# A change to a kernel

A Trainium2 kernel in raw Bass. Each change is traced through the code before it is run; then its result is given, and at the end why.

## The kernel

This version passes the check below. Parts that the changes do not touch are left out, as marked.

~~~python
import math
from contextlib import ExitStack
import numpy as np
import concourse.bass as bass
from concourse import mybir
P = 128
ALU = mybir.AluOpType
ACT = mybir.ActivationFunctionType
F32 = mybir.dt.float32
FR = mybir.dt.float32r
BF16 = mybir.dt.bfloat16
I32 = mybir.dt.int32
U32 = mybir.dt.uint32
AX_X = mybir.AxisListType.X
MAGIC = 1.5 * 2.0 ** 23
EPS = 1e-5
class Turn:
    def __init__(self, i, c, u=2):
        self.i, self.c, self.u = i, c, u
    def plus(self, d):
        return Turn(self.i, self.c + d, self.u)
    def times(self, m, d=0):
        return self.i * (self.u * m) + (self.c * m + d)
    @property
    def n(self):
        return self.times(1)
    def slot(self, ring):
        return self.c % ring
    def round(self, ring):
        return self.i * (self.u // ring) + self.c // ring
    @property
    def par(self):
        return self.slot(2)
    @property
    def half(self):
        return self.round(2)
    def n_from(self, first):
        return not isinstance(self.i, int) or self.n >= first
    def within(self, end):
        return not isinstance(self.i, int) or 0 <= self.n < end
def xattn_ffn_kernel(nc, x, ctx_in, pos, Wq, Wkv, Wout, bout, Wg, W1, W2, W3, out):
    B, N, D = x.shape
    CD = ctx_in.shape[2]
    E, H, _ = W1.shape
    TOKENS = B * N
    T = TOKENS // P
    KC = D // P
# ... lines 48 to 51 left out
    TR = 4
    SCALE = float(np.float32(1.0) / np.sqrt(np.float32(HD)))
    H2 = 64
    HP = P + H2
    RC = TOKENS + P
    NBLK = 2 * TOKENS // P + E - 1
    SPARE = E - 1
# ... lines 59 to 64 stand in the diff
    out_rows = out.rearrange("b n d -> (b n) d")
    pos_rows = pos.rearrange("b n c -> (b n) c").rearrange("(t p) c -> p t c", p=P)
    routed = nc.dram_tensor("routed_rows", (E * RC + SPARE * P, RW), F32, kind="Internal").ap()
    results = nc.dram_tensor("result_rows", (2 * TOKENS, D), F32, kind="Internal").ap()
    with ExitStack() as es:
        def sb(name, shape, dt=F32):
            return es.enter_context(nc.sbuf_tensor(name, shape, dt))
        def sem(name):
            return es.enter_context(nc.semaphore(name))
        ps_s = es.enter_context(nc.psum_tensor("logit_banks", [P, RG * 512], F32))
        ps_qkv = es.enter_context(nc.psum_tensor("qkv_banks", [P, 1024], F32))
        ps_nd = es.enter_context(nc.psum_tensor("bank6", [P, 512], F32))
        ps_tr = es.enter_context(nc.psum_tensor("bank7", [P, 512], F32))
        banks = [ps_s[:, n * 512:(n + 1) * 512] for n in range(RG)] + [ps_qkv[:, 0:512], ps_qkv[:, 512:1024],
# ... lines 79 to 84 stand in the diff
        x_sb = sb("x_sb", [P, 2, D])
        ctx_sb = sb("ctx_sb", [P, 2, CD])
# ... lines 87 to 96 left out
        negmax = sb("negmax", [P, 2, HEADS])
        mT = sb("mT", [HEADS, 2, P])
# ... lines 99 to 105 stand in the diff
        top8 = sb("top8", [P, T, 8])
        idx8 = sb("idx8", [P, 8], U32)
        onehot = sb("onehot", [P, 2, E])
        chosen = sb("chosen", [P, E], BF16)
        seen = sb("seen", [P, E], BF16)
        place = sb("place", [P, E])
        place2 = sb("place2", [P, 2, E])
        slots = sb("slots", [P, TR, 2], I32)
        ident = sb("ident", [P, P])
        tri = sb("tri", [P, P], BF16)
        ones_bf = sb("ones_bf", [P, P], BF16)
        mask32 = sb("mask32", [P, 32])
        mask = sb("mask", [P, GH])
# ... lines 119 to 126 stand in the diff
        iota_ei = sb("iota_ei", [P, E], I32)
        region = sb("region", [P, E])
# ... lines 129 to 136 stand in the diff
        wout_sb = sb("wout_sb", [P, KC, D + E])
        wg_raw = sb("wg_raw", [E, D])
        wg_sum = sb("wg_sum", [E, 1])
# ... lines 140 to 174 stand in the diff
            late = early("late", [P, 6144])
            mid = early("mid", [P, 4096])
            xT = early("xT", [P, TR, 3 * P])
        pT = late[:, 0:2048]
        vst = late[:, 2048:4096].rearrange("p (t v c) -> p t v c", t=2, c=32)
        qm = late[:, 4096:6144].rearrange("p (t c b h k) -> p t c b h k", t=2, c=KC, b=2, h=GH)
# ... lines 181 to 184 left out
        ms = mid[:, 2048:3072]
        rope_b, rot = mid[:, 3072:3584], mid[:, 3584:4096]
        w12_lo = sb("w12_lo", [P, E, KC, 2 * H], FR)
        w3_lo = sb("w3_lo", [P, E, D], FR)
        x_hi = sb("x_hi", [P, 2, D], FR)
# ... lines 190 to 195 stand in the diff
        w_in = sem("w_in")
        wf1_in = sem("wf1_in")
        wf2_in = sem("wf2_in")
# ... lines 199 to 202 left out
        dve_const = sem("dve_const")
        dve_step = sem("dve_step")
        rope_tables = sem("rope_tables")
        wt_done = sem("wt_done")
# ... lines 207 to 215 left out
        s_done, max_done, mT_done, mT_sb, ms_in, st_done, exp_done, pv_done = (
            sem(s) for s in ("s_done", "max_done", "mT_done", "mT_sb", "ms_in", "st_done", "exp_done", "pv_done"))
# ... lines 218 to 223 left out
        top_done, rank_done, rank_read, slot_done = (
            sem(s) for s in ("top_done", "rank_done", "rank_read", "slot_done"))
        route_step = sem("route_step")
# ... lines 227 to 234 stand in the diff
            sem(s) for s in ("bT_done", "bT_sb", "h_done", "silu_done", "gated_done", "hT_done", "hT_sb",
                             "y_done", "y_copied"))
        y_out = [sem(f"y_out{n}") for n in range(RB)]
        dest_done = sem("dest_done")
        wdiff_done, wexp_done, wtop_done = sem("wdiff_done"), sem("wexp_done"), sem("wtop_done")
        wg_done, wg_sb = sem("wg_done"), sem("wg_sb")
# ... lines 241 to 247 stand in the diff
        NWB = NWT - 10
        wt_banks = [banks[0], banks[1], banks[2], banks[3]]
# ... lines 250 to 257 stand in the diff
                return 1, n // KC, n % KC
            if n < E * KC + E:
# ... lines 260 to 262 left out
        def weight_copy(n):
            kind, e, c = weight_bank(n)
            ps = wt_banks[n % 4]
            if kind == 3:
                rest = w3_hi[H2:P, e, 1, :]
                return (w3_hi[:, e].rearrange("p c d -> p (c d)"), ps[:, 0:2 * D],
                        [(w3_lo[:, e], ps[:, 0:D], w3_hi[:, e, 0, :]), (rest, ps[H2:P, D:2 * D], rest)])
            first = 0 if kind == 1 else H
# ... lines 271 to 282 left out
        def apart(eng):
            eng.sem_inc(waits_over, 1)
        def wait_past(eng, semaphore, value):
            if not (isinstance(value, int) and value <= 0):
                eng.wait_ge(semaphore, value)
        def pipeline(body):
            def do(stage, t, *args):
                if t.within(T):
                    stage(t, *args)
            for c in range(-6, T + 4):
                body(do, Turn(0, c, TR))
        def blocks(eng, body, after, prepare=None):
            def do(stage, b):
                if b.within(NBLK):
                    stage(b)
            for c in range(NBLK + after):
# ... lines 299 to 311 stand in the diff
            do_banks(range(NWA + 4, NWB))
            stage(Turn(0, 0, RB))
            do_banks(range(NWB, NWB + 4))
            stage(Turn(0, 1, RB))
# ... lines 316 to 321 left out
        def _(sp):
            def load_tile(t):
                wait_past(sp, xb_done, t.n - 1)
                wait_past(sp, xT_done, t.n - 1)
                sp.dma_start(x_sb[:, t.par, :], x_rows[bass.ds(t.times(P), P), :]).then_inc(in_tile[t.par], 16)
                sp.dma_start(ctx_sb[:, t.par, :], ctx_rows[bass.ds(t.times(P), P), :]).then_inc(in_tile[t.par], 16)
            load_tile(Turn(0, 0, TR))
            sp.dma_start(wg_raw[:], Wg).then_inc(wg_in, 16)
            sp.dma_start(wq_raw[:], Wq.rearrange("(c p) n -> p c n", p=P)).then_inc(wqk_in, 16)
            sp.dma_start(wkv_raw[:], Wkv).then_inc(wqk_in, 16)
            sp.dma_start(pos_sb[:], pos_rows).then_inc(pos_in, 16)
            load_tile(Turn(0, 1, TR))
            sp.dma_start(bout_sb[:], bout.rearrange("(a n) -> a n", a=1).broadcast_to([P, D])).then_inc(w_in, 16)
            sp.dma_start(wout_sb[:, :, 0:D], Wout.rearrange("(c p) n -> p c n", p=P)).then_inc(w_in, 16)
            def load_ffn(c):
# ... lines 337 to 349 stand in the diff
            def send_max(t):
                sp.wait_ge(mT_sb, t.n + 1)
                wait_past(sp, st_done, t.times(2))
                for r in range(RG):
                    sp.dma_start(ms[32 * r:32 * r + 1, :].rearrange("a (g n) -> a g n", n=P),
                                 mT[8 * r:8 * r + 8, t.par, :]).then_inc(ms_in, 16)
            def body(do, t):
# ... lines 357 to 359 left out
                if t.c == 2:
# ... lines 361 to 376 stand in the diff
                wait_past(sp, dest_done, b.n - RB + 1)
# ... lines 378 to 399 stand in the diff
            nc.gpsimd.memset(ident[:], 0.0).then_inc(pool_step, 1)
            nc.gpsimd.memset(mask32[:], 1.0).then_inc(pool_step, 1)
            nc.gpsimd.memset(tri[:], 1.0).then_inc(pool_step, 1)
            nc.gpsimd.memset(pad_row[:], 0.0).then_inc(pool_step, 1)
            pool.wait_ge(pool_step, 4)
            nc.gpsimd.affine_select(out=ident[:], in_=ident[:], compare_op=ALU.not_equal, fill=1.0, base=0,
# ... lines 406 to 413 left out
            nc.gpsimd.iota(dest_i[:], [[P, T], [TOKENS, 2]], base=0, channel_multiplier=1).then_inc(pool_const, 1)
            nc.gpsimd.iota(iota_ei[:], [[1, E]], base=0, channel_multiplier=0).then_inc(pool_const, 1)
            nc.gpsimd.iota(jrow_i[:], [[1, NBLK]], base=0, channel_multiplier=0).then_inc(pool_const, 1)
            nc.gpsimd.memset(pad_row[:, D:RW], float(NOWHERE)).then_inc(pool_const, 1)
# ... lines 418 to 469 left out
            def body(do, t):
# ... lines 471 to 497 left out
        def _(dve):
# ... lines 499 to 506 left out
            def rope(t):
# ... lines 508 to 517 left out
                for i in range(2):
# ... lines 519 to 521 left out
                    for x in range(2):
                        ins = V.tensor_tensor(
# ... lines 524 to 569 left out
            def mark_choices(t):
                dve.wait_ge(route_step, t.times(4, 2))
                V.tensor_tensor(onehot[:], iota_e[:].unsqueeze(1).broadcast_to([P, 2, E]),
                                idx8[:, 0:2].unsqueeze(2).broadcast_to([P, 2, E]), ALU.is_equal).then_inc(route_step, 1)
            def join_choices(t):
                dve.wait_ge(route_step, t.times(4, 3))
                wait_past(dve, rank_done, t.n)
                V.tensor_tensor(chosen[:], onehot[:, 0, :], onehot[:, 1, :], ALU.add).then_inc(top_done, 1)
# ... lines 578 to 583 stand in the diff
                dve.wait_ge(rank_read, t.n + 1)
                V.tensor_tensor(place2[:], onehot[:], place[:].unsqueeze(1).broadcast_to([P, 2, E]), ALU.mult)\
                    .then_inc(route_step, 1)
            def set_slots(t):
                dve.wait_ge(route_step, t.times(4, 4))
                wait_past(dve, scattered[t.slot(TR)], t.round(TR) * 32)
                with nc.allow_low_precision(reason="sums of one row number and zeros"):
                    V.tensor_reduce(slots[:, t.slot(TR), :], place2[:], AX_X, ALU.add).then_inc(slot_done, 1)
            steps = [0]
            def step(ins):
# ... lines 594 to 596 left out
            V.memset(ones_row[:], 1.0).then_inc(dve_const, 1)
            V.memset(vst, 0.0).then_inc(dve_const, 1)
# ... lines 599 to 605 stand in the diff
                for h in range(2):
                    ins = V.memset(ones_pair[64 * h:64 * h + 64, par, 16 * h + 8 * par:16 * h + 8 * par + 8], 1.0)
            ins.then_inc(dve_const, 1)
            dve.wait_ge(pool_const, N_POOL_CONST)
            V.tensor_reduce(mask[:], mask32[:].rearrange("p (a h) -> p h a", h=GH), AX_X, ALU.add)\
                .then_inc(dve_const, 1)
            step(V.tensor_copy(iota_e[:], iota_ei[:]))
            V.tensor_scalar(region[:], iota_e[:], float(RC), None, ALU.mult).then_inc(dve_const, 1)
            V.tensor_copy(jrow[:], jrow_i[:]).then_inc(dve_const, 1)
            V.tensor_copy(dest[:], dest_i[:]).then_inc(dve_const, 1)
            def prepare():
# ... lines 617 to 619 left out
                V.tensor_scalar(wg_c[:], wg_raw[:], wg_mean[:, 0:1], None, ALU.add).then_inc(wg_centred, 1)
# ... lines 621 to 648 left out
            def split_weights(which):
                for n in which:
# ... lines 651 to 653 left out
                    for lo, ps, hi in weight_copy(n)[2]:
                        ins = V.tensor_tensor(lo, ps, hi.bitcast(F32), ALU.subtract)
                    ins.then_inc(wt_sb, 1)
            def body(do, t):
# ... lines 658 to 677 left out
                if is_first(t, 5):
# ... lines 679 to 708 stand in the diff
                dve.wait_ge(silu_done, b.n + 1)
                wait_past(dve, hT_done, b.n - 1)
                V.tensor_tensor(gated[:, b.par, 0:H], act_h[:, b.par, :], ps_h[b.par][:, H:2 * H], ALU.mult)
                V.tensor_tensor(gated[:, b.par, HP:HP + H - P], act_h[:, b.par, P:H], ps_h[b.par][:, H + P:2 * H],
                                ALU.mult).then_inc(gated_done, 1)
            def split_hT(b):
                dve.wait_ge(hT_hi, b.n + 1)
                V.tensor_tensor(h_lo[:, b.par].rearrange("p c t -> p (c t)"), ps_hT[b.par][:, 0:2 * P],
                                h_hi[:, b.par].rearrange("p c t -> p (c t)").bitcast(F32), ALU.subtract).then_inc(hT_sb, 1)
# ... lines 718 to 727 stand in the diff
            dve.wait_ge(wtop_done, 1)
            V.reciprocal(wtop[:, 0, :], wsum[:]).then_inc(wtop_done, 1)
# ... lines 730 to 754 stand in the diff
            def copy_xT(t):
                act.wait_ge(xT_done, t.n + 1)
                wait_past(act, v_done, t.n - TR + 1)
                S.activation(xT[:, t.slot(TR)], ps_tr[:, 0:3 * P], ACT.Copy).then_inc(xT_sb, 1)
            def copy_v(t):
                act.wait_ge(v_done, t.n + 1)
                wait_past(act, pv_done, t.times(2, -2))
                for c in range(2):
                    into = vst[64 * c:64 * c + 64, t.par].rearrange("p (j q) c -> p j q c", q=2)
# ... lines 764 to 801 left out
            def copy_weights(which):
                for n in which:
                    act.wait_ge(wt_done, n + 1)
                    hi, ps, _ = weight_copy(n)
# ... lines 806 to 826 left out
            def body(do, t):
# ... lines 828 to 842 left out
                    sines()
# ... lines 844 to 850 stand in the diff
                S.activation(x_hi[:, b.par, :], ps_tr[:, 0:D], ACT.Copy).then_inc(bT_hi, 1)
            def copy_hT(b):
                act.wait_ge(hT_done, b.n + 1)
                wait_past(act, y_done, b.n - 1)
                S.activation(h_hi[:, b.par].rearrange("p c t -> p (c t)"), ps_hT[b.par][:, 0:2 * P], ACT.Copy)\
                    .then_inc(hT_hi, 1)
            def copy_y(b):
                act.wait_ge(y_done, b.n + 1)
                wait_past(act, y_out[b.slot(RB)], b.round(RB) * 16)
                S.activation(y_sb[:, b.slot(RB), :], ps_y[b.par][:, 0:D], ACT.Copy).then_inc(y_copied, 1)
            def silu(b):
                act.wait_ge(h_done, b.n + 1)
                wait_past(act, gated_done, b.n - 1)
                S.activation(act_h[:, b.par, :], ps_h[b.par][:, 0:H], ACT.Silu).then_inc(silu_done, 1)
# ... lines 865 to 869 left out
            last_weights(copy_weights, copy_xbT)
# ... lines 871 to 883 stand in the diff
            def transpose_x(t):
                pe.wait_ge(xn_done, t.n + 1)
                pe.wait_ge(in_tile[t.par], t.half * 32 + 32)
# ... lines 887 to 890 left out
                M.transpose(ps_tr[:, D:D + P], ctx_sb[:, t.par, :], ident[:]).then_inc(xT_done, 1)
# ... lines 892 to 922 left out
            def logits(t):
                pe.wait_ge(km_done, t.times(KC, KC))
                wait_past(pe, exp_done, t.times(2, -2))
                for b in range(2):
                    for c in range(KC):
                        for r in range(RG):
                            rows = slice(32 * r, 32 * r + 32)
# ... lines 930 to 937 left out
            def shifted_logits(t):
                pe.wait_ge(qm_done, t.n + 1)
                pe.wait_ge(max_done, upto2(t.times(2, 4)))
                for b in range(2):
                    for c in range(KC):
                        for r in range(RG):
                            rows = slice(32 * r, 32 * r + 32)
# ... lines 945 to 957 left out
            def attend(t, c):
# ... lines 959 to 977 left out
                ins.then_inc(pv_done, 1)
            def project_out(t):
                pe.wait_ge(norm_done, t.n + 1)
                for c in range(KC):
                    ins = M.matmul(ps_nd[:, 0:D + E], attnT[:, c * P:(c + 1) * P], wout_sb[:, c, :],
                                   start=(c == 0), stop=(c == KC - 1))
                ins.then_inc(out_done, 1)
            def rank(t):
                pe.wait_ge(top_done, t.n + 1)
                wait_past(pe, chosen_done, t.n)
# ... lines 988 to 993 stand in the diff
                transpose_weights(banks_of(t, slot))
            def transpose_weights(which):
                for n in which:
                    kind, e, c = weight_bank(n)
                    if n == 0:
                        pe.wait_ge(exp_done, 2 * T)
                        pe.wait_ge(wf1_in, 32)
                    if n == E * KC:
# ... lines 1002 to 1007 stand in the diff
                    if kind == 3:
                        for d in range(KC):
# ... lines 1010 to 1017 stand in the diff
                pe.wait_ge(wg_centred, 1)
                for c in range(KC):
                    ins = M.transpose(ps_nd[:, c * E:(c + 1) * E], wg_c[:, c * P:(c + 1) * P], ident[0:E, 0:E])
                ins.then_inc(wg_done, 1)
            def make_gate_weights():
                pe.wait_ge(wg_sb, 1)
                pe.wait_ge(w_in, 16 * N_W)
# ... lines 1025 to 1043 left out
            def body(do, t):
# ... lines 1045 to 1067 left out
            pe.wait_ge(chosen_done, T)
            pe.wait_ge(x1_done, T)
            M.matmul(ps_k[:, 0:E], ones_bf[:], seen[:], start=True, stop=True).then_inc(cnt_done, 1)
            def transpose_block(b):
                pe.wait_ge(blk_in[b.slot(RB)], b.round(RB) * 16 + 16)
                wait_past(pe, bT_sb, b.n)
                for c in range(KC):
                    ins = M.transpose(ps_tr[:, c * P:(c + 1) * P], xb[:, b.slot(RB), c * P:(c + 1) * P], ident[:])
                ins.then_inc(bT_done, 1)
            ahead = [pe.alloc_register(f"expert{n}") for n in range(RB + 2)]
# ... lines 1078 to 1083 stand in the diff
            def expert_of(b):
                return experts[b.c - first_known[0]]
# ... lines 1086 to 1095 left out
            def transpose_hidden(b):
# ... lines 1097 to 1099 left out
                M.transpose(ps_hT[b.par][:, P:2 * P], gated[:, b.par, P:HP + H2], ident[:]).then_inc(hT_done, 1)
            def result(b):
# ... lines 1102 to 1104 left out
                main, rest = w3_hi[:, bass.ds(e, 1), 0, :], w3_hi[:, bass.ds(e, 1), 1, :]
                parts = [(h_hi, 0, main), (h_hi, 0, w3_lo[:, bass.ds(e, 1), :]), (h_hi, 1, rest),
                         (h_lo, 0, main), (h_lo, 1, rest)]
                for n, (h, c, w) in enumerate(parts):
                    ins = M.matmul(ps_y[b.par][:, 0:D], h[:, b.par, c, :], w.rearrange("p a d -> p (a d)"),
# ... lines 1110 to 1116 stand in the diff
            def ffn_body(do, b):
                do(hidden, b)
# ... lines 1119 to 1140 left out
~~~

## The check

Each version is built for the chip and then run in the instruction-level simulator with its race detector on. The run must end, and the outputs must be finite and agree with the reference within bounds. A version can fail by a data race, a semaphore race, a deadlock, NaN or inf, wrong values, a read of memory that it has not written, or a refusal by the build. The simulator fills memory that was never written with NaN and refuses most reads of bytes that still belong to an earlier tile.

## Change 1, to the kernel above

~~~diff
--- before.py
+++ after.py
@@ -59,6 +59,11 @@
     NPAIR = T + 6
     RW = D + 1
     NOWHERE = 1 << 20
+    T1 = 20
+    FULL = 2 * T1 - E + 1
+    EARLY = 2 * T1 + E - 1
+    REST = NBLK - FULL
+    UNITS = T // 2
     assert N == 64 and P == 2 * N and T % 8 == 0 and CD == P and D == 2 * P
     x_rows = x.rearrange("b n d -> (b n) d")
     ctx_rows = ctx_in.rearrange("b n d -> (b n) d")
@@ -79,6 +84,7 @@
                                                                        ps_nd, ps_tr]
         ps_q, ps_a, ps_rank = ps_qkv[:, 0:D], ps_qkv[:, D:D + E], ps_qkv[:, D + E:D + 2 * E]
         ps_mT = ps_qkv[0:HEADS, D + 2 * E:D + 2 * E + P]
+        ps_half = ps_qkv[:, D + 2 * E + P:D + 3 * E + P]
         ps_k, ps_v = ps_qkv[:, 512:768], ps_qkv[:, 768:1024]
         xres = sb("xres", [P, T, D])
         exp_i = sb("exp_i", [1, NBLK], I32)
@@ -99,7 +105,6 @@
         ones_row = sb("ones_row", [P, N])
         rden = sb("rden", [P, D])
         attnT = sb("attnT", [P, D])
-        xs = sb("xs", [P, TR, 2, RW])
         gate_x = sb("gate_x", [P, TR + 1, E])
         gate_s = sb("gate_s", [P, E])
         gate_b = sb("gate_b", [P, E])
@@ -119,8 +124,6 @@
         ones_pair = sb("ones_pair", [P, 2, 32])
         bout_sb = sb("bout_sb", [P, D])
         pos_sb = sb("pos_sb", [P, T, 2])
-        ang = sb("ang", [P, 2, T, 2, 2])
-        turns = sb("turns", [P, 2 * T * 4])
         cos_t = sb("cos_t", [P, T, 4])
         sin_t = sb("sin_t", [P, T, 2, 4])
         iota_e = sb("iota_e", [P, E])
@@ -129,8 +132,6 @@
         dest_i = sb("dest_i", [P, T, 2], I32)
         dest = sb("dest", [P, T, 2])
         pad_row = sb("pad_row", [P, RW])
-        wq_raw = sb("wq_raw", [P, KC, D])
-        wkv_raw = sb("wkv_raw", [P, 2 * D])
         wq_p = sb("wq_p", [P, KC, D + E])
         wk_p = sb("wk_p", [P, D])
         wv_p = sb("wv_p", [P, 2, P])
@@ -140,35 +141,54 @@
         wg_mean = sb("wg_mean", [E, 1])
         wg_c = sb("wg_c", [E, D])
         w12a = sb("w12a", [P, E, D])
-        w12b = sb("w12b", [H - P, E, D])
+        w2a = sb("w2a", [P, E, D])
+        w12b = sb("w12b", [P, E, D])
         w12_hi = sb("w12_hi", [P, E, KC, 2 * H], FR)
         w3_raw = sb("w3_raw", [P, KC, E, HP + H2])
         w3_hi = sb("w3_hi", [P, E, 2, D], FR)
-        cntf = sb("cntf", [1, E])
-        nblk = sb("nblk", [1, E])
-        nblk2 = sb("nblk2", [1, E])
-        skip = sb("skip", [1, E])
-        blk_end = sb("blk_end", [1, E])
-        onesrow = sb("onesrow", [1, E])
+        onesrow = sb("onesrow", [1, 2 * E])
         jrow_i = sb("jrow_i", [1, NBLK], I32)
         jrow = sb("jrow", [1, NBLK])
-        ended = w3_raw[0:1].rearrange("p c e h -> p (c e h)")[:, 0:NBLK * E].rearrange("p (n e) -> p n e", e=E)
-        ended_n = w3_raw[0:1].rearrange("p c e h -> p (c e h)")[:, NBLK * E:2 * NBLK * E].rearrange("p (n e) -> p n e", e=E)
-        blk_exp = sb("blk_exp", [1, NBLK])
-        blk_first = sb("blk_first", [1, NBLK])
-        blk_row = sb("blk_row", [1, NBLK])
+        row_i = sb("row_i", [1, NBLK], I32)
+        half_cnt = sb("half_cnt", [1, E])
+        half_up = sb("half_up", [1, E])
+        half_down = sb("half_down", [1, E])
+        full_end = sb("full_end", [1, E + 1])
+        full_cnt = sb("full_cnt", [1, E])
+        full_skip = sb("full_skip", [1, E])
+        full_past = sb("full_past", [1, FULL, E])
+        full_jump = sb("full_jump", [1, FULL, E])
+        full_row = sb("full_row", [1, FULL])
+        full_exp = sb("full_exp", [1, FULL])
+        cntf = sb("cntf", [1, E])
         cnt_i = sb("cnt_i", [1, E], I32)
-        row_i = sb("row_i", [1, NBLK], I32)
+        all_up = sb("all_up", [1, E])
+        seg_cnt = sb("seg_cnt", [1, 2 * E])
+        seg_end = sb("seg_end", [1, 2 * E])
+        seg_from = sb("seg_from", [1, 2 * E + 1])
+        seg_skip = sb("seg_skip", [1, 2 * E])
+        rest_base = sb("rest_base", [1, 1])
+        rest_exp = sb("rest_exp", [1, REST])
+        rest_row = sb("rest_row", [1, REST])
+        spread = w3_raw[0:1].rearrange("p c e h -> p (c e h)")
+        seg_past = spread[:, 0:REST * 2 * E].rearrange("p (n s) -> p n s", s=2 * E)
+        seg_jump = spread[:, REST * 2 * E:2 * REST * 2 * E].rearrange("p (n s) -> p n s", s=2 * E)
         RB = 8
         xb = sb("xb", [P, RB, RW])
-        act_h = sb("act_h", [P, 2, H])
-        gated = sb("gated", [P, 2, HP + H2])
         kqT_third = sb("kqT_third", [P, 512])
         blk_dest = sb("blk_dest", [P, RB], I32)
         wdiff = sb("wdiff", [P, T])
         wexp = sb("wexp", [P, T])
         wsum = sb("wsum", [P, T])
         wtop = sb("wtop", [P, 2, T])
+        with ExitStack() as startup:
+            def first(name, shape):
+                return startup.enter_context(nc.sbuf_tensor(name, shape, F32))
+            wq_raw = first("wq_raw", [P, KC, D])
+            wkv_raw = first("wkv_raw", [P, 2 * D])
+            ang = first("ang", [P, 2, T, 2, 2])
+            turns = first("turns", [P, 2 * T * 4])
+        xs = sb("xs", [P, TR, 2, RW])
         with ExitStack() as attention:
             def early(name, shape):
                 return attention.enter_context(nc.sbuf_tensor(name, shape, F32))
@@ -190,6 +210,8 @@
         x_lo = sb("x_lo", [P, 2, D], FR)
         h_hi = sb("h_hi", [P, 2, 2, P], FR)
         h_lo = sb("h_lo", [P, 2, 2, P], FR)
+        act_h = sb("act_h", [P, 2, H])
+        gated = sb("gated", [P, 2, HP + H2])
         wqk_in = sem("wqk_in")
         wqk_ready = sem("wqk_ready")
         pos_in = sem("pos_in")
@@ -227,8 +249,8 @@
         chosen_done = sem("chosen_done")
         scattered = [sem(f"scattered{n}") for n in range(TR)]
         spare_in = sem("spare_in")
-        cnt_done, cnt_i_done, tab_step, row_done, pad_in, pad2_in = (
-            sem(s) for s in ("cnt_done", "cnt_i_done", "tab_step", "row_done", "pad_in", "pad2_in"))
+        cnt_done, cnt_i_done, tab_step, full_done, rest_done, pad_in = (
+            sem(s) for s in ("cnt_done", "cnt_i_done", "tab_step", "full_done", "rest_done", "pad_in"))
         blk_in = [sem(f"blk_in{n}") for n in range(RB)]
         bT_hi, hT_hi = sem("bT_hi"), sem("hT_hi")
         bT_done, bT_sb, h_done, silu_done, gated_done, hT_done, hT_sb, y_done, y_copied = (
@@ -241,7 +263,7 @@
         y_back = [sem(f"y_back{n}") for n in range(4)]
         half_done, o_done = sem("half_done"), sem("o_done")
         o_stored = [sem(f"o_stored{n}") for n in range(4)]
-        N_POOL_CONST, N_DVE_CONST, N_W = 9, 11, 2
+        N_POOL_CONST, N_DVE_CONST, N_W = 9, 10, 2
         NWT = 2 * E * KC + E
         SLOT_BANKS = (0, 4, 4, 0, 4, 4, 0, 0, 4, 4, 0, 0)
         NWA = sum(SLOT_BANKS)
@@ -250,8 +272,8 @@
         ps_h, ps_y, ps_hT = banks[0:2], banks[2:4], banks[4:6]
         woutT, boutT = late[:, 0:512], late[:, 512:768]
         y_sb = w12a[:, 0:RB, :]
-        y_in = mid[:].rearrange("p (v k a d) -> p v k a d", v=4, k=2, a=2)
-        o_sb = late[:, 0:2048].rearrange("p (v a d) -> p v a d", v=4, a=2)
+        y_in = w3_raw[:].rearrange("p c e h -> p (c e h)").rearrange("p (v k a d) -> p v k a d", v=4, k=2, a=2)
+        o_sb = w12b[:].rearrange("p e d -> p (e d)").rearrange("p (v a d) -> p v a d", v=4, a=2)
         y_half = rope_a[:].rearrange("p (a d) -> p a d", a=2)
         def weight_bank(n):
             if n < E * KC:
@@ -299,13 +321,17 @@
                 if prepare and c > RB and c < NBLK and (c - 2) % RB == 0:
                     prepare(c - 2)
                 body(do, Turn(0, c, RB))
-        def pad_experts(eng, first, padded):
-            eng.wait_ge(cnt_i_done, 1)
+        def unit_at(c):
+            first = EARLY + 10
+            return [v for v in range(T1 // 2) if first + (7 * v) // 5 == c]
+        def pad_experts(eng, first):
             counts = [eng.alloc_register(f"count{first + n}") for n in range(E // 2)]
             eng.load(counts, cnt_i[0:1, first:first + E // 2])
             for n, reg in enumerate(counts):
                 rows = eng.snap(reg, min_val=0, max_val=TOKENS)
-                eng.dma_start(routed[bass.ds(rows + (first + n) * RC, P), :], pad_row[:]).then_inc(padded, 16)
+                eng.dma_start(routed[bass.ds(rows + (first + n) * RC, P), :], pad_row[:]).then_inc(pad_in, 16)
+        def early_in(n, ring):
+            return len(range(n, EARLY, ring))
         def last_weights(do_banks, stage, prepare=lambda: None):
             do_banks(range(NWA, NWA + 4))
             prepare()
@@ -337,13 +363,17 @@
                 if c == 2:
                     sp.dma_start(w12a[:], W1[:, 0:P, :].rearrange("e h d -> h e d")).then_inc(wf1_in, 16)
                 if c == 4:
-                    sp.dma_start(w12b[:], W1[:, P:H, :].rearrange("e h d -> h e d")).then_inc(wf1_in, 16)
+                    sp.dma_start(w12b[0:H - P], W1[:, P:H, :].rearrange("e h d -> h e d")).then_inc(wf1_in, 16)
                 if c in (6, 8):
                     k = (c - 6) // 2
                     sp.dma_start(w3_raw[:, k, :, 0:H], W3[:, k * P:(k + 1) * P, :].rearrange("e p h -> p e h"))\
                         .then_inc(wf3_in, 16)
                     sp.dma_start(w3_raw[:, k, :, HP:HP + H - P],
                                  W3[:, k * P:(k + 1) * P, P:H].rearrange("e p h -> p e h")).then_inc(wf3_in, 16)
+                if c == 18:
+                    sp.dma_start(w2a[:], W2[:, 0:P, :].rearrange("e h d -> h e d")).then_inc(wf2_in, 16)
+                if c == 20:
+                    sp.dma_start(w12b[H2:H2 + H - P], W2[:, P:H, :].rearrange("e h d -> h e d")).then_inc(wf2_in, 16)
                 if 10 <= c < 10 + SPARE:
                     r0 = E * RC + (c - 10) * P
                     sp.dma_start(routed[r0:r0 + P, :], pad_row[:]).then_inc(spare_in, 16)
@@ -361,16 +391,7 @@
                     sp.wait_ge(pool_const, N_POOL_CONST)
                 load_ffn(t.c)
             pipeline(body)
-            sp.wait_ge(wt_done, E * KC)
-            sp.dma_start(w12a[:], W2[:, 0:P, :].rearrange("e h d -> h e d")).then_inc(wf2_in, 16)
-            sp.dma_start(w12b[:], W2[:, P:H, :].rearrange("e h d -> h e d")).then_inc(wf2_in, 16)
-            pad_experts(sp, 0, pad_in)
-            sp.wait_ge(row_done, 1)
-            sp.wait_ge(pad_in, 16 * (E // 2))
-            sp.wait_ge(pad2_in, 16 * (E // 2))
-            sp.wait_ge(spare_in, 16 * SPARE)
-            for par in range(TR):
-                sp.wait_ge(scattered[par], 32 * (T // TR))
+            back = results.rearrange("(k r) d -> k r d", k=2)
             def load_block(b):
                 wait_past(sp, bT_done, b.n - RB + 1)
                 apart(sp)
@@ -378,22 +399,56 @@
                 apart(sp)
                 row = sp.value_load(row_i[0:1, bass.ds(b.n, 1)], min_val=0, max_val=E * RC + (SPARE - 1) * P)
                 sp.dma_start(xb[:, b.slot(RB), :], routed[bass.ds(row, P), :]).then_inc(blk_in[b.slot(RB)], 16)
-            blocks(sp, lambda do, b: do(load_block, b), 0)
+            def load_results(v):
+                wait_past(sp, o_done, 2 * v - 6)
+                for k in range(2):
+                    sp.dma_start(y_in[:, v % 4, k],
+                                 back[k, v * 2 * P:(v + 1) * 2 * P, :].rearrange("(a p) d -> p a d", p=P))\
+                        .then_inc(y_back[v % 4], 16)
+            def store_unit(v):
+                sp.wait_ge(o_done, 2 * v + 2)
+                sp.dma_start(out_rows[v * 2 * P:(v + 1) * 2 * P, :].rearrange("(a p) d -> p a d", p=P), o_sb[:, v % 4])\
+                    .then_inc(o_stored[v % 4], 16)
+            sp.wait_ge(full_done, 1)
+            for par in range(TR):
+                sp.wait_ge(scattered[par], 32 * (T1 // TR))
+            stored = 0
+            for c in range(NBLK):
+                if c == FULL:
+                    sp.wait_ge(rest_done, 1)
+                    sp.wait_ge(pad_in, 16 * E)
+                    sp.wait_ge(spare_in, 16 * SPARE)
+                    for par in range(TR):
+                        sp.wait_ge(scattered[par], 32 * (T // TR))
+                load_block(Turn(0, c, RB))
+                if c == RB:
+                    sp.wait_ge(cnt_i_done, 1)
+                    pad_experts(sp, 0)
+                    pad_experts(sp, E // 2)
+                if c == EARLY + 7:
+                    for n in range(RB):
+                        sp.wait_ge(y_out[n], 16 * early_in(n, RB))
+                    for v in range(4):
+                        load_results(v)
+                for v in unit_at(c - 5):
+                    store_unit(v)
+                    if v + 4 < T1 // 2:
+                        load_results(v + 4)
+                    stored = v + 1
+            for v in range(stored, T1 // 2):
+                store_unit(v)
+                if v + 4 < T1 // 2:
+                    load_results(v + 4)
             for n in range(RB):
-                sp.wait_ge(y_out[n], 16 * ((NBLK - n + RB - 1) // RB))
-            back = results.rearrange("(k r) d -> k r d", k=2)
-            def load_results(i, u):
-                for k in range(2):
-                    r0 = i * (8 * P) + u * 2 * P
-                    sp.dma_start(y_in[:, u, k], back[k, bass.ds(r0, 2 * P), :].rearrange("(a p) d -> p a d", p=P))\
-                        .then_inc(y_back[u], 16)
+                sp.wait_ge(y_out[n], 16 * len(range(n, NBLK, RB)))
+            for v in range(T1 // 2, T1 // 2 + 4):
+                load_results(v)
+            for v in range(T1 // 2, UNITS):
+                store_unit(v)
+                if v + 4 < UNITS:
+                    load_results(v + 4)
             for u in range(4):
-                load_results(0, u)
-            with sp.Fori(1, T // 8) as i:
-                for u in range(4):
-                    sp.wait_ge(o_done, i * 8 + (2 * u - 6))
-                    apart(sp)
-                    load_results(i, u)
+                sp.wait_ge(o_stored[u], 16 * (UNITS // 4))
         @block.gpsimd
         def _(pool):
             nc.gpsimd.memset(minus_half[:], -0.5).then_inc(pool_const, 1)
@@ -578,6 +633,8 @@
             def place_tokens(t):
                 dve.wait_ge(rank_done, t.n + 1)
                 wait_past(dve, chosen_done, t.n)
+                if t.n == T1:
+                    V.tensor_copy(half_cnt[:], ps_half[0:1, :])
                 V.tensor_tensor(place[:], ps_rank, region[:], ALU.add).then_inc(rank_read, 1)
                 V.tensor_tensor(seen[:], seen[:], chosen[:], ALU.add).then_inc(chosen_done, 1)
             def select_places(t):
@@ -599,7 +656,6 @@
             V.memset(seen[:], 0.0).then_inc(dve_const, 1)
             V.memset(w3_raw[:, :, :, H:HP], 0.0)
             V.memset(w3_raw[:, :, :, HP + H - P:], 0.0).then_inc(dve_const, 1)
-            V.memset(gated[:], 0.0).then_inc(dve_const, 1)
             V.memset(ones_bf[:], 1.0).then_inc(dve_const, 1)
             step(V.memset(ones_pair[:], 0.0))
             for par in range(2):
@@ -679,30 +735,79 @@
                     prepare()
                 weights(t, 2)
                 weights(t, 3)
-            pipeline(body)
-            dve.wait_ge(cnt_done, 1)
-            dve.wait_ge(wt_done, E * KC + E)
+                full_blocks(t.c - T1 - 3)
             tabs = [0]
             def tab(ins):
                 tabs[0] += 1
                 ins.then_inc(tab_step, 1)
                 dve.wait_ge(tab_step, tabs[0])
+            def whole(into, count, shift):
+                tab(V.tensor_scalar(into, count, 1.0 / P, shift, ALU.mult, ALU.add))
+                tab(V.tensor_scalar(into, into, MAGIC, None, ALU.add))
+                tab(V.tensor_scalar(into, into, MAGIC, None, ALU.subtract))
+            DOWN, UP = -0.5 + 0.5 / P, (P - 1) / P - 0.5 + 0.5 / P
+            def full_blocks(step):
+                je = [1, FULL, E]
+                ends = full_end[:, 1:E + 1]
+                if step == 0:
+                    V.memset(full_end[:, 0:1], 0.0)
+                    dve.wait_ge(rank_read, T1 + 1)
+                    whole(half_down[:], half_cnt[:], DOWN)
+                if step == 1:
+                    tab(V.tensor_tensor_scan(ends, onesrow[:, 0:E], half_down[:], 0.0, ALU.mult, ALU.add))
+                    tab(V.tensor_scalar(ends, ends, float(FULL), None, ALU.min))
+                    tab(V.tensor_tensor(full_cnt[:], ends, full_end[:, 0:E], ALU.subtract))
+                    tab(V.tensor_scalar(full_skip[:], full_cnt[:], -float(P), float(RC), ALU.mult, ALU.add))
+                if step == 2:
+                    tab(V.tensor_tensor(full_past[:], jrow[:, 0:FULL].unsqueeze(2).broadcast_to(je),
+                                        ends.unsqueeze(1).broadcast_to(je), ALU.is_ge))
+                    tab(V.tensor_tensor(full_jump[:], full_past[:], full_skip[:].unsqueeze(1).broadcast_to(je), ALU.mult))
+                if step == 3:
+                    tab(V.tensor_reduce(full_row[:], full_jump[:], AX_X, ALU.add))
+                    tab(V.scalar_tensor_tensor(full_row[:], jrow[:, 0:FULL], float(P), full_row[:], ALU.mult, ALU.add))
+                    V.tensor_copy(row_i[:, 0:FULL], full_row[:])
+                if step == 4:
+                    tab(V.tensor_reduce(full_exp[:], full_past[:], AX_X, ALU.add))
+                    V.tensor_scalar(exp_i[:, 0:FULL], full_exp[:], float(E - 1), None, ALU.min).then_inc(full_done, 1)
+                if step == 5:
+                    whole(half_up[:], half_cnt[:], UP)
+            def rest_blocks(step):
+                js = [1, REST, 2 * E]
+                if step == 0:
+                    whole(all_up[:], cntf[:], UP)
+                if step == 1:
+                    V.tensor_tensor(seg_cnt[:, 0:E], half_up[:], full_cnt[:], ALU.subtract)
+                    tab(V.tensor_tensor(seg_cnt[:, E:2 * E], all_up[:], half_up[:], ALU.subtract))
+                    V.scalar_tensor_tensor(seg_from[:, 0:E], full_cnt[:], float(P), region[0:1, :], ALU.mult, ALU.add)
+                    V.scalar_tensor_tensor(seg_from[:, E:2 * E], half_up[:], float(P), region[0:1, :], ALU.mult, ALU.add)
+                    tab(V.memset(seg_from[:, 2 * E:2 * E + 1], float(E * RC)))
+                if step == 2:
+                    tab(V.tensor_tensor_scan(seg_end[:], onesrow[:], seg_cnt[:], float(FULL), ALU.mult, ALU.add))
+                    tab(V.tensor_tensor(seg_skip[:], seg_from[:, 1:2 * E + 1], seg_from[:, 0:2 * E], ALU.subtract))
+                    tab(V.scalar_tensor_tensor(seg_skip[:], seg_cnt[:], -float(P), seg_skip[:], ALU.mult, ALU.add))
+                    tab(V.tensor_scalar(rest_base[:], seg_from[:, 0:1], -float(P * FULL), None, ALU.add))
+                if step == 3:
+                    tab(V.tensor_tensor(seg_past, jrow[:, FULL:NBLK].unsqueeze(2).broadcast_to(js),
+                                        seg_end[:].unsqueeze(1).broadcast_to(js), ALU.is_ge))
+                if step == 4:
+                    tab(V.tensor_tensor(seg_jump, seg_past, seg_skip[:].unsqueeze(1).broadcast_to(js), ALU.mult))
+                if step == 5:
+                    tab(V.tensor_reduce(rest_row[:], seg_jump, AX_X, ALU.add))
+                if step == 6:
+                    tab(V.scalar_tensor_tensor(rest_row[:], jrow[:, FULL:NBLK], float(P), rest_row[:], ALU.mult, ALU.add))
+                    V.tensor_scalar(row_i[:, FULL:NBLK], rest_row[:], rest_base[:, 0:1], None, ALU.add)
+                if step == 7:
+                    tab(V.tensor_reduce(rest_exp[:], seg_past, AX_X, ALU.add))
+                if step == 8:
+                    tab(V.scalar_tensor_tensor(rest_exp[:], seg_past[:, :, E - 1], -float(E), rest_exp[:],
+                                               ALU.mult, ALU.add))
+                    tab(V.scalar_tensor_tensor(rest_exp[:], seg_past[:, :, 2 * E - 1], -float(E), rest_exp[:],
+                                               ALU.mult, ALU.add))
+                    V.tensor_copy(exp_i[:, FULL:NBLK], rest_exp[:]).then_inc(rest_done, 1)
+            pipeline(body)
+            dve.wait_ge(cnt_done, 1)
             tab(V.tensor_copy(cntf[:], ps_k[0:1, 0:E]))
             V.tensor_copy(cnt_i[:], cntf[:]).then_inc(cnt_i_done, 1)
-            tab(V.tensor_scalar(nblk[:], cntf[:], 1.0 / P, (P - 1) / P - 0.5 + 0.5 / P, ALU.mult, ALU.add))
-            tab(V.tensor_scalar(nblk[:], nblk[:], MAGIC, None, ALU.add))
-            tab(V.tensor_scalar(nblk2[:], nblk[:], MAGIC, None, ALU.subtract))
-            V.tensor_scalar(skip[:], nblk2[:], -float(P), float(RC), ALU.mult, ALU.add)
-            tab(V.tensor_tensor_scan(blk_end[:], onesrow[:], nblk2[:], 0.0, ALU.mult, ALU.add))
-            je = [1, NBLK, E]
-            tab(V.tensor_tensor(ended, jrow[:].unsqueeze(2).broadcast_to(je),
-                                blk_end[:].unsqueeze(1).broadcast_to(je), ALU.is_ge))
-            tab(V.tensor_tensor(ended_n, ended, skip[:].unsqueeze(1).broadcast_to(je), ALU.mult))
-            tab(V.tensor_reduce(blk_first[:], ended_n, AX_X, ALU.add))
-            tab(V.scalar_tensor_tensor(blk_row[:], jrow[:], float(P), blk_first[:], ALU.mult, ALU.add))
-            V.tensor_copy(row_i[:], blk_row[:]).then_inc(row_done, 1)
-            tab(V.tensor_reduce(blk_exp[:], ended, AX_X, ALU.add))
-            tab(V.tensor_scalar(exp_i[:], blk_exp[:], float(E - 1), None, ALU.min))
             tab(V.tensor_tensor(wdiff[:], top8[:, :, 1], top8[:, :, 0], ALU.subtract))
             V.tensor_tensor(wdiff[:], wdiff[:], rstd[:, 6:6 + T, 1], ALU.mult).then_inc(wdiff_done, 1)
             def gate(b):
@@ -718,10 +823,30 @@
             def split_xbT(b):
                 dve.wait_ge(bT_hi, b.n + 1)
                 V.tensor_tensor(x_lo[:, b.par, :], ps_tr[:, 0:D], x_hi[:, b.par, :].bitcast(F32), ALU.subtract).then_inc(bT_sb, 1)
+            def combine(v):
+                u = v % 4
+                dve.wait_ge(y_back[u], 32 * (v // 4) + 32)
+                wait_past(dve, o_done, 2 * v)
+                for a in range(2):
+                    t = 2 * v + a
+                    V.scalar_tensor_tensor(y_half[:, a], y_in[:, u, 0, a], wtop[:, 0, t:t + 1], xres[:, t, :],
+                                           ALU.mult, ALU.add).then_inc(half_done, 1)
+                wait_past(dve, o_stored[u], 16 * (v // 4))
+                for a in range(2):
+                    t = 2 * v + a
+                    dve.wait_ge(half_done, t + 1)
+                    V.scalar_tensor_tensor(o_sb[:, u, a], y_in[:, u, 1, a], wtop[:, 1, t:t + 1], y_half[:, a],
+                                           ALU.mult, ALU.add).then_inc(o_done, 1)
             def ffn_body(do, b):
                 do(gate, b)
                 do(split_hT, b.plus(-1))
                 do(split_xbT, b.plus(2))
+                rest_blocks(b.c - 2)
+                for v in unit_at(b.c):
+                    combine(v)
+            dve.wait_ge(pv_done, 2 * T)
+            V.memset(gated[:, :, H:HP], 0.0)
+            V.memset(gated[:, :, HP + H - P:HP + H2], 0.0)
             last_weights(split_weights, split_xbT)
             dve.wait_ge(wexp_done, 1)
             V.tensor_scalar(wsum[:], wexp[:], 1.0, None, ALU.add).then_inc(wtop_done, 1)
@@ -730,25 +855,9 @@
             dve.wait_ge(wtop_done, 2)
             V.tensor_tensor(wtop[:, 1, :], wexp[:], wtop[:, 0, :], ALU.mult).then_inc(wtop_done, 1)
             blocks(dve, ffn_body, 1)
-            def combine(i, u):
-                dve.wait_ge(y_back[u], i * 32 + 32)
-                wait_past(dve, o_done, i * 8 + 2 * u)
-                for a in range(2):
-                    t = i * 8 + (2 * u + a)
-                    V.scalar_tensor_tensor(y_half[:, a], y_in[:, u, 0, a], wtop[:, 0, bass.ds(t, 1)],
-                                           xres[:, bass.ds(t, 1), :].rearrange("p a d -> p (a d)"),
-                                           ALU.mult, ALU.add).then_inc(half_done, 1)
-                wait_past(dve, o_stored[u], i * 16)
-                for a in range(2):
-                    t = i * 8 + (2 * u + a)
-                    dve.wait_ge(half_done, t + 1)
-                    V.scalar_tensor_tensor(o_sb[:, u, a], y_in[:, u, 1, a], wtop[:, 1, bass.ds(t, 1)], y_half[:, a],
-                                           ALU.mult, ALU.add).then_inc(o_done, 1)
-            for u in range(4):
-                combine(0, u)
-            with dve.Fori(1, T // 8) as i:
-                for u in range(4):
-                    combine(i, u)
+            dve.wait_ge(wtop_done, 3)
+            for v in range(T1 // 2, UNITS):
+                combine(v)
         @block.scalar
         def _(act):
             S = nc.scalar
@@ -844,7 +953,6 @@
                 weights(t, 2)
                 weights(t, 3)
             pipeline(body)
-            pad_experts(act, E // 2, pad2_in)
             def copy_xbT(b):
                 act.wait_ge(bT_done, b.n + 1)
                 wait_past(act, h_done, b.n - 1)
@@ -871,13 +979,6 @@
             act.wait_ge(wdiff_done, 1)
             S.activation(wexp[:], wdiff[:], ACT.Exp).then_inc(wexp_done, 1)
             blocks(act, ffn_body, 2)
-            with act.Fori(0, T // 8) as i:
-                for u in range(4):
-                    act.wait_ge(o_done, i * 8 + (2 * u + 2))
-                    act.dma_start(out_rows[bass.ds(i * (8 * P) + u * 2 * P, 2 * P), :].rearrange(
-                        "(a p) d -> p a d", p=P), o_sb[:, u]).then_inc(o_stored[u], 16)
-            for u in range(4):
-                act.wait_ge(o_stored[u], 16 * (T // 8))
         @block.tensor
         def _(pe):
             M = nc.tensor
@@ -988,6 +1089,8 @@
                 pe.wait_ge(mT_sb, upto(t.n + 4))
                 pe.wait_ge(rope_done, upto(t.n + 5))
                 pe.wait_ge(gate_x_done, upto(t.n + 5))
+                if t.n == T1:
+                    M.matmul(ps_half, ones_bf[:], seen[:], start=True, stop=True)
                 M.matmul(ps_rank, tri[:], chosen[:], start=True, stop=False)
                 M.matmul(ps_rank, ones_bf[:], seen[:], start=False, stop=True).then_inc(rank_done, 1)
             def weights(t, slot):
@@ -1002,6 +1105,7 @@
                         pe.wait_ge(wf3_in, 64)
                     if n == E * KC + E:
                         pe.wait_ge(wf2_in, 32)
+                    wide, rest = (w12a, 0) if kind == 1 else (w2a, H2)
                     if n >= 4:
                         pe.wait_ge(wt_sb, n - 3)
                     ps = wt_banks[n % 4]
@@ -1010,8 +1114,9 @@
                             M.transpose(ps[:, d * P:(d + 1) * P], w3_raw[:, d, e, 0:P], ident[:])
                             ins = M.transpose(ps[:, D + d * P:D + (d + 1) * P], w3_raw[:, d, e, P:HP + H2], ident[:])
                     else:
-                        M.transpose(ps[:, 0:P], w12a[:, e, c * P:(c + 1) * P], ident[:])
-                        ins = M.transpose(ps[:, P:H], w12b[:, e, c * P:(c + 1) * P], ident[0:H - P, 0:H - P])
+                        M.transpose(ps[:, 0:P], wide[:, e, c * P:(c + 1) * P], ident[:])
+                        ins = M.transpose(ps[:, P:H], w12b[rest:rest + H - P, e, c * P:(c + 1) * P],
+                                          ident[rest:rest + H - P, rest:rest + H - P])
                     ins.then_inc(wt_done, 1)
             pe.wait_ge(pool_const, N_POOL_CONST)
             def transpose_wg():
@@ -1078,6 +1183,8 @@
             experts, first_known = [], [0]
             def load_experts(first):
                 count = min(RB + 2, NBLK - first) if isinstance(first, int) else RB + 2
+                if first + count > FULL:
+                    pe.wait_ge(rest_done, 1)
                 pe.load(ahead[:count], exp_i[0:1, bass.ds(first, count)])
                 first_known[0] = first if isinstance(first, int) else 0
                 experts[:] = [pe.snap(r, min_val=0, max_val=E - 1) for r in ahead[:count]]
@@ -1110,7 +1217,7 @@
                                    start=(n == 0), stop=(n == len(parts) - 1))
                 ins.then_inc(y_done, 1)
             def first_experts():
-                pe.wait_ge(wdiff_done, 1)
+                pe.wait_ge(full_done, 1)
                 load_experts(0)
             last_weights(transpose_weights, transpose_block, first_experts)
             pe.wait_ge(wt_sb, NWT)
~~~

### Trace

1. Hunks in order.
- Constants: T1=20, FULL, EARLY, REST, UNITS.
- `ps_half`: new slice of the first `ps_qkv` bank.
- `xs` moves into space released by `wq_raw`, `wkv_raw`, `ang`, `turns`.
- `w2a` is new; `w12b` becomes [P,E,D]. New one-partition table buffers; `spread` views `w3_raw`.
- `act_h` and `gated` move behind `h_lo`, over the attention area.
- `row_done` and `pad2_in` give way to `full_done`, `rest_done`; N_DVE_CONST 11 to 10.
- `y_in` views `w3_raw`; `o_sb` views `w12b`.
- SP: W2 loads at c=18 and 20, all padding, result loads, output stores.
- DVE: `half_cnt`, two table builders, `combine` inside the FFN loop, narrower `gated` memsets.
- ACT: pads and stores removed.
- PE: extra matmul at T1, W2 operands, expert waits.

2. Sizes. `o_sb[:, u, a]` must be D=256 wide, so E*D = 4*2*256 and E=8. `y_in` needs KC*E*(HP+H2)=2*8*256=4096=4*2*2*256, which agrees. `ps_half` is columns 400..408, inside the 512-column bank. FULL=33, EARLY=47, NBLK=2T+7. T is not printed; T=32 is used for hand runs (NBLK=71, REST=38, UNITS=16).

3. Is 33 always available as full blocks? Tiles 0..19 place 40*128 rows. The eight remainders sum to a multiple of 128 below 8*128, so at most 7 blocks are lost: at least 33. `DOWN`: count 128k gives k-0.496, count 128k+127 gives k+0.496; both round to k. `UP`: 128k gives k+0.496, 128k+1 gives k+0.504; k and k+1. The rounding is right.

4. Full rows: ends are clipped at 33, `full_skip` = RC-128*cnt, row = 128*j + sum of skips past. For expert e this is e*RC+128*(j-end of e-1). Right, and j<33 never passes a clipped end.

5. Rest table: `seg_cnt` is half_up-full_cnt, then all_up-half_up. At j=33 `rest_base` gives seg_from[0]; each passed segment adds from[s+1]-from[s]-128*cnt. Past all 16, the row is E*RC+128*(j-end), at most 7 spare blocks, matching SPARE=7. Expert: 16-8-8=0 past the end, s-8 in the second half. The indices stay in range. Half-up totals at most 47, so every row of tiles 0..19 lies in blocks 0..46.

6. Does `half_cnt` hold tiles 0..19? PE's `rank(20)` waits `chosen_done` 20 before `M.matmul(ps_half, ones_bf[:], seen[:]...)`. DVE waits `rank_done` 21, copies `ps_half`, and only afterwards increments `rank_read`; `seen` gains tile 20 later. Both bank writes stand behind the waits of `rank`. The new group is complete before `ps_rank` starts, so the bit clearing that the Trainium skill's "PSUM — Partial Sum Buffer" describes harms no partial sum here. `full_blocks(0)` runs at c=23; stages lag at most 3, so place 20 is already queued. Steps 0..5 are c=23..28, inside c<36.

7. PE's early wait was `wdiff_done`, which also put `ps_k`'s read before bank reuse. Is that lost? Weight banks wait for `wt_sb` from DVE's `split_weights`, queued after `cntf`'s copy, and `transpose_hidden(1)` follows `gated_done`. Bank 5 remains protected.

8. PE experts: first=0 reads 0..9 after `full_done`; first=16 reads to 25; first=24 reaches 34>33 and waits `rest_done`. DVE produces it at c=10 (step 8). PE meets the wait at c=26, SP at 33. No cycle.

9. SP scatter wait: `32 * (T1 // TR)` = 160 on each of four semaphores. Could tile 20 fill tile 16's increments? `set_slots` for tile 20 waits for 160 in the same slot first, so no. Blocks under 33 read rows below the half counts; later scatters and pads write at or above them. Pads: 8 DMAs give 128 = 16*E. They start at c=8, after `cnt_i_done`, which DVE raises before its block loop.

10. W2 path: transposes n>=24 use `w2a` and `w12b[64:...]` with `ident[64:..., 64:...]`; both operands start on partition 64, a legal row tile, and the diagonal square is an identity. `wf2_in` gets 32. No wait for W1's transposes is needed, since `w2a` is a tensor of its own and in `w12b` the partitions differ. `y_sb` over `w12a` needs n<16 finished; it is.

11. `spread` in `w3_raw`: 2*38*16=1216 floats, written from c=5, after DVE's split of every weight bank followed `wt_done`. SP's `load_results` comes after `rest_done` (c=33 against c=54). Ordered.

12. `gated` and `act_h` now lie over attention storage. DVE memsets gaps H:HP and HP+H-P:HP+H2 after `dve.wait_ge(pv_done, 2 * T)`; attention's last product implies that xT, rope and pT readers are through. The two gate writes cover 0:H and HP:HP+H-P, so PE's reads 0:P and P:256 find no unwritten byte. One increment is gone, and N_DVE_CONST drops by one.

13. `xs` over the startup buffers: the xs writers are in lines left out. Routed data for tile 0 need the projected weights and rope tables, so old readers precede it; an early fill of only the last column cannot be excluded from print. This stays an open risk.

14. Early units: `unit_at` gives v=0..9 at c=57,58,59,61,62,64,65,66,68,69. SP at c=54 waits `y_out`: 96 for n=0..6, 80 for n=7. Block 47 cannot help block 39, because `copy_y` waits for 80 before it. SP stores v at c+5: 62, 63, 64, 66, 67, 69, 70; `stored`=7; 7..9 follow the loop. Is there a cycle? DVE at c=62 needs block 64, and SP before load 64 needs only units 0 and 1 (DVE c=57, 58). combine(7) at 66 needs load 7, issued with the first four then again? Correction: loads 0..3 are initial, so 7 comes with store 3 at SP c=66, which needs DVE c=61. combine(9) at 69 needs load 9 and store 5 at SP c=69, needing DVE c=64. All progress.

15. Slots: `load_results(v)` waits o_done 2v-6, the end of combine(v-4). `combine` waits 32*(v//4)+32 and o_stored 16*(v//4). After the loop, loads 10..13 ask o_done up to 20, met by ten units. Final o_stored is 64 = 16*16//4.

16. Is `wtop` read before its wait? `wait_ge(wtop_done, 3)` now follows the blocks while combine(0) is at c=57. Many `tab` waits on later DVE instructions lie between, and the Vector queue is strict FIFO, so the product has finished. `y_half` still views `rope_a`, whose allocation is left out; the `[:]` form, unlike the slices of late and mid, suggests its own tensor, but were it in mid it would now collide with live FFN weights.

17. Space: about 11.4 KB added (`w2a` 8192, tables), about 10.6 KB recovered by overlays and removed tables. Growth is small; the total cannot be formed.

18. Weighing: no printed line yields a fault. The riskiest new access is the early read of `results` against running scatters, closed by `sp.wait_ge(y_out[n], 16 * early_in(n, RB))`. Remaining doubts are the unseen xs writers and `rope_a`'s place. The version is expected to pass.

Verdict before the run: it passes the check (chance of passing: 77 in 100).

### Result

The version passed the check. It also gave the right result on a Trainium2 chip.

## Why change 1 passed

A near version deadlocked:

~~~text
DeadlockException: Deadlock detected!
simulate(): machine quiescent with 6 timeline(s) still parked — deadlock:
  Core 0: PE waits for SP, SP waits for DVE, DVE waits for ACT, ACT waits for PE.
  Core 0: PE is stuck at I-16118 (EventSemaphore, just before kernel.py:1179): blk_in1 (Sem181) is 112 and must be >= 128. SP I-1522 (DMACopy, kernel.py:401) would add 16, but comes 9 instructions after I-1501, where SP is stuck; 1 more instruction would add to it.
[cut]
~~~

From that version to this one:

~~~diff
--- before.py
+++ after.py
@@ -413,5 +413,5 @@
             for par in range(TR):
                 sp.wait_ge(scattered[par], 32 * (T1 // TR))
-            loaded, stored = 0, 0
+            stored = 0
             for c in range(NBLK):
                 if c == FULL:
@@ -431,12 +431,13 @@
                     for v in range(4):
                         load_results(v)
-                    loaded = 4
-                if c > EARLY + 8 and loaded < T1 // 2:
-                    store_unit(stored)
-                    load_results(loaded)
-                    stored, loaded = stored + 1, loaded + 1
-            while stored < T1 // 2:
-                store_unit(stored)
-                stored += 1
+                for v in unit_at(c - 5):
+                    store_unit(v)
+                    if v + 4 < T1 // 2:
+                        load_results(v + 4)
+                    stored = v + 1
+            for v in range(stored, T1 // 2):
+                store_unit(v)
+                if v + 4 < T1 // 2:
+                    load_results(v + 4)
             for n in range(RB):
                 sp.wait_ge(y_out[n], 16 * len(range(n, NBLK, RB)))
~~~

The place that could most easily break is SP's position: the queue that loads blocks now also waits for finished output units. `unit_at` puts `combine(0)` at DVE c=57 (EARLY+10), and that trip first runs `split_xbT` for block 59. SP therefore must not wait for unit 0 before it has issued load 59.

This version uses `for v in unit_at(c - 5): store_unit(v)`. Unit 0 is stored at SP c=62, after load 62, three loads past the block needed. Every later unit stored inside the loop keeps that distance.

The near version stored as soon as `c > EARLY + 8`, so at c=56. `store_unit(0)` waits `o_done` 2, with loads 57 to 59 still behind it. The message fits: PE lacks `blk_in1` at 128, which is slot 1, round 7, block 57. The DMA that would add it comes 9 instructions after SP's stuck one. SP's wait on DVE is likely that `o_done` wait. DVE waits for ACT (likely `bT_hi`), ACT for PE (likely `bT_done`), and PE for SP.

The rule comes from the code and message: instructions on one queue issue in order, so a wait must not stand before a load that its own producer needs. The version passed both simulator and chip.

The trace in hindsight. Step 14 decided it: it ran SP's store trips against DVE's unit trips and found that load 64 needs only units 0 and 1. Recounted: units at 57, 58, 59, 61, 62, 64, 65, 66, 68, 69, and stores at 62 to 70 with `stored`=7 for T=32.

Step 18 ranked the read of `results` as riskiest, whereas the near run points to step 14's cycle.

T=32, the stage lag in step 6, the xs writers in step 13 and the place of `rope_a` in step 16 rested on lines left out. The passing check and the right result on the chip show no harm from xs or `rope_a` in those runs; T stays unprinted.

To carry over. When a load queue also gets waits for results of the same loop, compute for each wait the last load its producer needs, prefetch distance included, and check that this load is issued before the wait.
